# Layer 1 attention values: projected by the tensor engine from the transposed context, in place of a raw context load with Wv folded into Wo

A Trainium2 kernel in raw Bass, reviewed for correctness before it was run.

## The reference

~~~python
import numpy as np
import jax
import jax.numpy as jnp
def _softmax(x, axis=-1):
    return jax.nn.softmax(x, axis=axis)
def _gelu(x):
    return jax.nn.gelu(x, approximate=True)
def _silu(x):
    return jax.nn.silu(x)
def _sigmoid(x):
    return jax.nn.sigmoid(x)
def _layernorm(x, axis=-1, eps=1e-05):
    m = jnp.mean(x, axis=axis, keepdims=True)
    v = jnp.var(x, axis=axis, keepdims=True)
    return (x - m) / jnp.sqrt(v + eps)
def _scatter_add(tgt, idx, src, axis=0):
    return tgt.at[idx].add(src)
def _segment_sum(src, seg, n):
    return jax.ops.segment_sum(src, seg, n)
kernel_name = 'mk_flamingo_gated_d2_seqx_r8_ba69bd'
def setup_inputs(seed: int=0):
    np.random.seed(seed)
    _w = jnp.asarray
    def _rec_inputs():
        import jax
        import jax.numpy as jnp
        _rk = jax.random.key(seed)
        x = -0.0002928 + 1 * jax.random.normal(jax.random.fold_in(_rk, 1), (128, 64, 128), jnp.float32)
        _lenS = 64 - jax.random.randint(jax.random.fold_in(_rk, 7), (128,), 0, max(1, 64 // 4) + 1, jnp.int32)
        _lenS2 = 64 - jax.random.randint(jax.random.fold_in(_rk, 8), (128,), 0, max(1, 64 // 4) + 1, jnp.int32)
        _ctx_1024P = jax.random.normal(jax.random.fold_in(_rk, 11), (128, 16, 128), jnp.float32)
        _ctx_1024c = jax.random.dirichlet(jax.random.fold_in(_rk, 511), 0.3 * jnp.ones((16,), jnp.float32), (128, 64))
        _ctx_1024t = jnp.einsum('bsk,bkd->bsd', _ctx_1024c, _ctx_1024P)
        _ctx_1024t = _ctx_1024t * jax.lax.rsqrt(jnp.mean(jnp.square(_ctx_1024t)) + 1e-12) * 0.953939
        ctx_1024 = -1.39393e-06 + 0.999914 * (_ctx_1024t + 0.3 * jax.random.normal(jax.random.fold_in(_rk, 611), (128, 64, 128), jnp.float32))
        _validS = jnp.arange(64)[None, :] < _lenS[:, None]
        _validS2 = jnp.arange(64)[None, :] < _lenS2[:, None]
        _causal = jnp.tril(jnp.ones((64, 64), dtype=bool))
        mask_Bx1x1xS2_if1 = jnp.where(jnp.ones((128, 1, 1, 64), dtype=bool), 1, 0).astype(jnp.int32)
        _g = jax.random.normal(jax.random.fold_in(_rk, 9001), (2, 2), jnp.float32)
        _g = jnp.sign(_g) * jnp.maximum(jnp.abs(_g), 1.0) + (_g == 0) * 1.0
        g_xattn = _g[0]
        g_ffn = _g[1]
        return (x, ctx_1024, mask_Bx1x1xS2_if1, g_xattn, g_ffn)
    x, ctx_1024, mask_Bx1x1xS2_if1, g_xattn, g_ffn = _rec_inputs()
    def _L0_xattn_setup():
        import jax, jax.numpy as jnp
        import numpy as np
        D_MODEL = 128
        N_HEADS = 16
        D_K = D_MODEL // N_HEADS
        WINDOW = 128
        NEG = -1000000000.0
        key = jax.random.key(seed)
        ks = jax.random.split(key, 11)
        B, S = (2, 256)
        scale = 1.0 / np.sqrt(D_MODEL)
        inp = {'Q': jax.random.normal(ks[0], (B, S, D_MODEL), jnp.float32), 'K': jax.random.normal(ks[1], (B, S, D_MODEL), jnp.float32), 'V': jax.random.normal(ks[2], (B, S, D_MODEL), jnp.float32), 'Wq': jax.random.normal(ks[3], (D_MODEL, D_MODEL), jnp.float32) * scale, 'bq': jnp.zeros((D_MODEL,), jnp.float32), 'Wk': jax.random.normal(ks[4], (D_MODEL, D_MODEL), jnp.float32) * scale, 'bk': jnp.zeros((D_MODEL,), jnp.float32), 'Wv': jax.random.normal(ks[5], (D_MODEL, D_MODEL), jnp.float32) * scale, 'bv': jnp.zeros((D_MODEL,), jnp.float32), 'Wo': jax.random.normal(ks[6], (D_MODEL, D_MODEL), jnp.float32) * scale, 'bo': jnp.zeros((D_MODEL,), jnp.float32)}
        return inp
    _L0_xattn_all = _L0_xattn_setup()
    _L0_xattn_in = {k: v for k, v in _L0_xattn_all.items() if k in ('Wq', 'bq', 'Wk', 'bk', 'Wv', 'bv', 'Wo', 'bo')}
    del _L0_xattn_all
    def _L0_ffn_setup():
        import jax, jax.numpy as jnp
        import numpy as np
        B, S, D, F, E, K = (4, 256, 128, 512, 8, 2)
        key = jax.random.key(seed)
        ks = jax.random.split(key, 6)
        std = 0.02
        x = jax.random.normal(ks[0], (B, S, D), dtype=jnp.float32)
        router_w = jax.random.normal(ks[1], (E, D), dtype=jnp.float32) * std
        W1 = jax.random.normal(ks[2], (E, D, F), dtype=jnp.float32) * std
        b1 = jnp.zeros((E, F), dtype=jnp.float32)
        W2 = jax.random.normal(ks[3], (E, F, D), dtype=jnp.float32) * std
        b2 = jnp.zeros((E, D), dtype=jnp.float32)
        return {'x': x, 'router_w': router_w, 'W1': W1, 'b1': b1, 'W2': W2, 'b2': b2}
    _L0_ffn_all = _L0_ffn_setup()
    _L0_ffn_in = {k: v for k, v in _L0_ffn_all.items() if k in ('router_w', 'W1', 'b1', 'W2', 'b2')}
    del _L0_ffn_all
    def _L1_xattn_setup():
        import jax, jax.numpy as jnp
        import numpy as np
        EMBED = 128
        HEADS = 16
        HEAD_DIM = EMBED // HEADS
        B, S = (4, 256)
        key = jax.random.key(seed)
        ks = jax.random.split(key, 8)
        values = jax.random.normal(ks[0], (B, S, EMBED), dtype=jnp.float32)
        keys_in = jax.random.normal(ks[1], (B, S, EMBED), dtype=jnp.float32)
        query = jax.random.normal(ks[2], (B, S, EMBED), dtype=jnp.float32)
        mask = jnp.ones((B, 1, 1, S), dtype=jnp.int32)
        sc = 1.0 / np.sqrt(HEAD_DIM)
        Wv = jax.random.normal(ks[3], (HEAD_DIM, HEAD_DIM), dtype=jnp.float32) * sc
        Wk = jax.random.normal(ks[4], (HEAD_DIM, HEAD_DIM), dtype=jnp.float32) * sc
        Wq = jax.random.normal(ks[5], (HEAD_DIM, HEAD_DIM), dtype=jnp.float32) * sc
        Wo = jax.random.normal(ks[6], (EMBED, EMBED), dtype=jnp.float32) * (1.0 / np.sqrt(EMBED))
        bo = jnp.zeros((EMBED,), dtype=jnp.float32)
        return {'values': values, 'keys': keys_in, 'query': query, 'mask': mask, 'Wv': Wv, 'Wk': Wk, 'Wq': Wq, 'Wo': Wo, 'bo': bo}
    _L1_xattn_all = _L1_xattn_setup()
    _L1_xattn_in = {k: v for k, v in _L1_xattn_all.items() if k in ('Wv', 'Wk', 'Wq', 'Wo', 'bo')}
    del _L1_xattn_all
    def _L1_ffn_setup():
        import jax, jax.numpy as jnp
        import numpy as np
        D_MODEL = 128
        E = 4
        MIN_E = 1
        TH_LO = 0.5
        TH_HI = 2.0
        key = jax.random.key(seed)
        ks = jax.random.split(key, 12)
        B, N, D, H = (4, 256, D_MODEL, 2 * D_MODEL)
        s = 0.02
        return {'x': jax.random.normal(ks[0], (B, N, D), dtype=jnp.float32), 'gate_w': jax.random.normal(ks[1], (D, E), dtype=jnp.float32) * s, 'gate_b': jnp.zeros((E,), dtype=jnp.float32), 'dp_w1': jax.random.normal(ks[2], (D, D // 2), dtype=jnp.float32) * s, 'dp_b1': jnp.zeros((D // 2,), dtype=jnp.float32), 'dp_w2': jax.random.normal(ks[3], (D // 2, 1), dtype=jnp.float32) * s, 'dp_b2': jnp.zeros((1,), dtype=jnp.float32), 'ew1': jax.random.normal(ks[4], (E, D, H), dtype=jnp.float32) * s, 'eb1': jnp.zeros((E, H), dtype=jnp.float32), 'ew2': jax.random.normal(ks[5], (E, H, D), dtype=jnp.float32) * s, 'eb2': jnp.zeros((E, D), dtype=jnp.float32)}
    _L1_ffn_all = _L1_ffn_setup()
    _L1_ffn_in = {k: v for k, v in _L1_ffn_all.items() if k in ('gate_w', 'gate_b', 'dp_w1', 'dp_b1', 'dp_w2', 'dp_b2', 'ew1', 'eb1', 'ew2', 'eb2')}
    del _L1_ffn_all
    return {'x': x, 'ctx_1024': ctx_1024, 'mask_Bx1x1xS2_if1': mask_Bx1x1xS2_if1, 'g_xattn': g_xattn, 'g_ffn': g_ffn, 'L0_xattn_Wq': _L0_xattn_in['Wq'], 'L0_xattn_bq': _L0_xattn_in['bq'], 'L0_xattn_Wk': _L0_xattn_in['Wk'], 'L0_xattn_bk': _L0_xattn_in['bk'], 'L0_xattn_Wv': _L0_xattn_in['Wv'], 'L0_xattn_bv': _L0_xattn_in['bv'], 'L0_xattn_Wo': _L0_xattn_in['Wo'], 'L0_xattn_bo': _L0_xattn_in['bo'], 'L0_ffn_router_w': _L0_ffn_in['router_w'], 'L0_ffn_W1': _L0_ffn_in['W1'], 'L0_ffn_b1': _L0_ffn_in['b1'], 'L0_ffn_W2': _L0_ffn_in['W2'], 'L0_ffn_b2': _L0_ffn_in['b2'], 'L1_xattn_Wv': _L1_xattn_in['Wv'], 'L1_xattn_Wk': _L1_xattn_in['Wk'], 'L1_xattn_Wq': _L1_xattn_in['Wq'], 'L1_xattn_Wo': _L1_xattn_in['Wo'], 'L1_xattn_bo': _L1_xattn_in['bo'], 'L1_ffn_gate_w': _L1_ffn_in['gate_w'], 'L1_ffn_gate_b': _L1_ffn_in['gate_b'], 'L1_ffn_dp_w1': _L1_ffn_in['dp_w1'], 'L1_ffn_dp_b1': _L1_ffn_in['dp_b1'], 'L1_ffn_dp_w2': _L1_ffn_in['dp_w2'], 'L1_ffn_dp_b2': _L1_ffn_in['dp_b2'], 'L1_ffn_ew1': _L1_ffn_in['ew1'], 'L1_ffn_eb1': _L1_ffn_in['eb1'], 'L1_ffn_ew2': _L1_ffn_in['ew2'], 'L1_ffn_eb2': _L1_ffn_in['eb2']}
def reference(x, ctx_1024, mask_Bx1x1xS2_if1, g_xattn, g_ffn, L0_xattn_Wq, L0_xattn_bq, L0_xattn_Wk, L0_xattn_bk, L0_xattn_Wv, L0_xattn_bv, L0_xattn_Wo, L0_xattn_bo, L0_ffn_router_w, L0_ffn_W1, L0_ffn_b1, L0_ffn_W2, L0_ffn_b2, L1_xattn_Wv, L1_xattn_Wk, L1_xattn_Wq, L1_xattn_Wo, L1_xattn_bo, L1_ffn_gate_w, L1_ffn_gate_b, L1_ffn_dp_w1, L1_ffn_dp_b1, L1_ffn_dp_w2, L1_ffn_dp_b2, L1_ffn_ew1, L1_ffn_eb1, L1_ffn_ew2, L1_ffn_eb2):
    import jax
    import jax.numpy as jnp
    def _L0_xattn_ref(Q, K, V, Wq, bq, Wk, bk, Wv, bv, Wo, bo):
        import jax, jax.numpy as jnp
        import numpy as np
        D_MODEL = 128
        N_HEADS = 16
        D_K = D_MODEL // N_HEADS
        WINDOW = 128
        NEG = -1000000000.0
        B, S, _ = Q.shape
        q = Q @ Wq + bq
        k = K @ Wk + bk
        v = V @ Wv + bv
        q = q.reshape(B, S, N_HEADS, D_K).transpose(0, 2, 1, 3)
        k = k.reshape(B, S, N_HEADS, D_K).transpose(0, 2, 1, 3)
        v = v.reshape(B, S, N_HEADS, D_K).transpose(0, 2, 1, 3)
        scores = jnp.einsum('bhqd,bhkd->bhqk', q, k) / jnp.sqrt(jnp.float32(D_K))
        rel = jnp.arange(S)[None, :] - jnp.arange(S)[:, None]
        win = (rel >= -WINDOW) & (rel <= WINDOW)
        scores = jnp.where(win[None, None], scores, NEG)
        probs = jax.nn.softmax(scores, axis=-1)
        out = jnp.einsum('bhqk,bhkd->bhqd', probs, v)
        out = out.transpose(0, 2, 1, 3).reshape(B, S, D_MODEL)
        return out @ Wo + bo
    def _L0_ffn_ref(x, router_w, W1, b1, W2, b2):
        import jax, jax.numpy as jnp
        import numpy as np
        B, S, D, F, E, K = (4, 256, 128, 512, 8, 2)
        logits = jnp.einsum('bsd,ed->bse', x, router_w)
        probs = jax.nn.softmax(logits, axis=-1)
        top_p, top_i = jax.lax.top_k(probs, K)
        top_p = top_p / (jnp.sum(top_p, axis=-1, keepdims=True) + 1e-08)
        out = jnp.zeros_like(x)
        for e in range(E):
            w_e = jnp.sum(jnp.where(top_i == e, top_p, 0.0), axis=-1)
            h = jax.nn.gelu(jnp.einsum('bsd,df->bsf', x, W1[e]) + b1[e])
            y = jnp.einsum('bsf,fd->bsd', h, W2[e]) + b2[e]
            out = out + w_e[..., None] * y
        return out
    def _L1_xattn_ref(values, keys, query, mask, Wv, Wk, Wq, Wo, bo):
        import jax, jax.numpy as jnp
        import numpy as np
        EMBED = 128
        HEADS = 16
        HEAD_DIM = EMBED // HEADS
        B, S = (4, 256)
        n = query.shape[0]
        vl, kl, ql = (values.shape[1], keys.shape[1], query.shape[1])
        h, d = (HEADS, HEAD_DIM)
        v = values.reshape(n, vl, h, d)
        k = keys.reshape(n, kl, h, d)
        q = query.reshape(n, ql, h, d)
        v = jnp.einsum('nlhd,ed->nlhe', v, Wv)
        k = jnp.einsum('nlhd,ed->nlhe', k, Wk)
        q = jnp.einsum('nlhd,ed->nlhe', q, Wq)
        energy = jnp.einsum('nqhd,nkhd->nhqk', q, k)
        energy = jnp.where(mask == 0, jnp.float32(-1e+20), energy)
        attn = jax.nn.softmax(energy / jnp.sqrt(jnp.float32(EMBED)), axis=3)
        out = jnp.einsum('nhql,nlhd->nqhd', attn, v).reshape(n, ql, h * d)
        return out @ Wo.T + bo
    def _L1_ffn_ref(x, gate_w, gate_b, dp_w1, dp_b1, dp_w2, dp_b2, ew1, eb1, ew2, eb2):
        import jax, jax.numpy as jnp
        import numpy as np
        D_MODEL = 128
        E = 4
        MIN_E = 1
        TH_LO = 0.5
        TH_HI = 2.0
        B, N, D = x.shape
        xf = x.reshape(B * N, D)
        T = B * N
        h = jax.nn.relu(xf @ dp_w1 + dp_b1)
        entropy = jax.nn.softplus(h @ dp_w2 + dp_b2)[:, 0]
        norm = jnp.clip((entropy - TH_LO) / (TH_HI - TH_LO), 0.0, 1.0)
        k_tok = jnp.clip(jnp.round(MIN_E + norm * (E - MIN_E)).astype(jnp.int32), MIN_E, E)
        logits = xf @ gate_w + gate_b
        top_logits, top_idx = jax.lax.top_k(logits, E)
        pos = jnp.arange(E)
        sel = pos[None, :] < k_tok[:, None]
        masked = jnp.where(sel, top_logits, -jnp.inf)
        w_top = jax.nn.softmax(masked, axis=-1)
        dense_w = jnp.zeros((T, E), dtype=xf.dtype).at[jnp.arange(T)[:, None], top_idx].set(w_top)
        hid = jax.nn.relu(jnp.einsum('td,edh->teh', xf, ew1) + eb1[None, :, :])
        y = jnp.einsum('teh,ehd->ted', hid, ew2) + eb2[None, :, :]
        out = jnp.einsum('te,ted->td', dense_w, y)
        return out.reshape(B, N, D)
    x = x + jnp.tanh(g_xattn[0]) * _L0_xattn_ref(_layernorm(x, axis=-1), ctx_1024, ctx_1024, L0_xattn_Wq, L0_xattn_bq, L0_xattn_Wk, L0_xattn_bk, L0_xattn_Wv, L0_xattn_bv, L0_xattn_Wo, L0_xattn_bo)
    x = x + jnp.tanh(g_ffn[0]) * _L0_ffn_ref(_layernorm(x, axis=-1), L0_ffn_router_w, L0_ffn_W1, L0_ffn_b1, L0_ffn_W2, L0_ffn_b2)
    x = x + jnp.tanh(g_xattn[1]) * _L1_xattn_ref(ctx_1024, ctx_1024, _layernorm(x, axis=-1), mask_Bx1x1xS2_if1, L1_xattn_Wv, L1_xattn_Wk, L1_xattn_Wq, L1_xattn_Wo, L1_xattn_bo)
    x = x + jnp.tanh(g_ffn[1]) * _L1_ffn_ref(_layernorm(x, axis=-1), L1_ffn_gate_w, L1_ffn_gate_b, L1_ffn_dp_w1, L1_ffn_dp_b1, L1_ffn_dp_w2, L1_ffn_dp_b2, L1_ffn_ew1, L1_ffn_eb1, L1_ffn_ew2, L1_ffn_eb2)
    return x
_drawn_inputs = setup_inputs
def setup_inputs(seed=0):
    import zlib
    import numpy as np
    out = dict(_drawn_inputs(seed))
    spreads = {'g_ffn': (-1.0, 0.6),
     'L0_xattn_bq': (0.0, 0.373),
     'L0_xattn_bk': (0.0, 0.8),
     'L0_xattn_bv': (0.0, 0.1),
     'L0_xattn_bo': (0.0, 0.1),
     'L0_ffn_b1': (0.0, 0.575),
     'L0_ffn_b2': (0.0, 0.1),
     'L1_xattn_bo': (0.0, 0.1),
     'L1_ffn_gate_b': (0.0, 0.1),
     'L1_ffn_dp_b1': (0.0, 0.1),
     'L1_ffn_eb1': (0.0, 0.55),
     'L1_ffn_eb2': (0.0, 0.1)}
    factors = {}
    for name, (base, spread) in spreads.items():
        noise = np.random.default_rng([zlib.crc32(name.encode()), seed]).standard_normal(out[name].shape)
        drawn = base * np.exp(spread * noise) if base else spread * noise
        out[name] = jnp.asarray(drawn.astype(out[name].dtype))
    for name, factor in factors.items():
        out[name] = (out[name] * factor).astype(out[name].dtype)
    return out
~~~

## The kernel before

This version passed the check below.

Parts that the change does not touch are left out, as marked.

~~~python
import numpy as np
import concourse.bass as bass
from concourse import mybir
from contextlib import ExitStack
F32 = mybir.dt.float32
F32R = mybir.dt.float32r
BF16 = mybir.dt.bfloat16
I32 = mybir.dt.int32
ALU = mybir.AluOpType
ACT = mybir.ActivationFunctionType
AX = mybir.AxisListType.X
P = 128
B, S, DM = 128, 64, 128
H, DK = 16, 8
TOK = B * S
TILES = TOK // P
GROUPS = TILES // 2
GT = 2 * P
VW = 2 * DK + 2
E0, F0 = 8, 512
FB0 = F0 // P
E1, F1 = 4, 256
FB1 = F1 // P
CH = 512
HD1 = DM // 2
ET = 256
NT = 2 * TOK // ET + E0
RE = TOK + ET
EPS = 1e-5
BIG = 3e38
NEG = -1e20
SCALES = (DK ** -0.5, DM ** -0.5)
ROUND = 12582912.0
C_ID, C_TRI, C_IND = 0, 128, 256
C_BLK = 384
C_QUAD = C_BLK + 4
C_DESC = C_QUAD + 4
C_BASE = C_DESC + E0
C_ROW = C_BASE + E0
C_THR = C_ROW + NT
C_TIE = C_THR + TOK // ET
C_ALL = C_TIE + E1 * E1
# ... lines 43 to 61 left out
SETUP, LATE = 16 * 8, 16 * 12
# ... lines 63 to 86 left out
def build(nc, A, out):
    with ExitStack() as ctx:
        def sb(name, shape, dt=F32):
            return ctx.enter_context(nc.sbuf_tensor(name, shape, dt))
        def sem(name):
            return ctx.enter_context(nc.semaphore(name))
        ps_s = ctx.enter_context(nc.psum_tensor("ps_s", [P, 4, 512], F32))
        ps_p = ctx.enter_context(nc.psum_tensor("ps_p", [P, 2, 512], F32))
        ps_m = ctx.enter_context(nc.psum_tensor("ps_m", [P, 2, 512], F32))
# ... lines 96 to 132 left out
        PT = [sb(f"PT{i}", [P, 512]) for i in range(4)]
        rden = sb("rden", [P, 2, 8, 2])
        On = [sb(f"On{i}", [P, 2, DM]) for i in range(2)]
        OT = [sb(f"OT{i}", [P, GT]) for i in range(2)]
# ... lines 137 to 189 left out
        EX = 2 * F0 + 2 * FB0 * ET
# ... lines 191 to 196 left out
        d_all = late(EX + (E0 + 4) * DM, TILES * E0).rearrange("p (t e) -> p t e", e=E0)
        assert TILES * S <= EX and EX + (E0 + 4) * DM + TILES * E0 <= TOK
        maskn = xn3T[0:2, 0:TILES * S].bitcast(I32).rearrange("b (t k) -> b t k", t=TILES)
        b1s = [sb(f"b1s{i}", [P, FB0]) for i in range(4)]
        ysb = [w1a[:, 2 * GT * i:2 * GT * (i + 1)].rearrange("p (s t d) -> p s t d", s=2, t=2) for i in range(2)]
        gi = [sb(f"gi{i}", [P, 4], I32) for i in range(2)]
        t1 = sb("t1", [P, 2, HD1])
        t2 = sb("t2", [P, 2, HD1])
        z_all = sb("z_all", [P, TILES])
        gl = sb("gl", [P, TILES, E1])
        big = [Pr[i][:, 0:2, :].rearrange("p a (t e f) -> p (a t) e f", e=E1, f=E1) for i in range(2)]
        sel = Pr[0][:, 2, 0:TILES * E1].rearrange("p (t e) -> p t e", e=E1)
        we = sb("we", [P, TILES, E1])
        ent, ent2, gmx, kt = (sb(n, [P, TILES]) for n in ("ent", "ent2", "gmx", "kt"))
        hD = [Kbd[i][:, :, :, :].rearrange("p a b k -> p (a b k)").rearrange("p (f t) -> p f t", f=FB1)
              for i in range(2)]
        ctxv = [w2a[:, 4 * DM * i:4 * DM * (i + 1)] for i in range(2)]
        lists = nc.dram_tensor("lists", [E0 * RE, DM], F32, kind="Internal").ap()
        louts = nc.dram_tensor("louts", [NT * ET, DM], F32, kind="Internal").ap()
        ident = cst[:, C_ID:C_ID + P]
        blk, quad = cst[:, C_BLK:C_BLK + 4], cst[:, C_QUAD:C_QUAD + 4]
        desc = cst[:, C_DESC:C_DESC + E0]
        base = cst[:, C_BASE:C_BASE + E0]
        bank6, bank7 = ps_m[:, 0, :], ps_m[:, 1, :]
        lg_bank, kq_bank, rk_bank, v_bank = (ps_s[:, i, :] for i in range(4))
        setup_in, late_in, x_in0, x_in1, experts_in = (sem(n) for n in (
            "setup_in", "late_in", "x_in0", "x_in1", "experts_in"))
        ctx_in = [sem("ctx_in0"), sem("ctx_in1")]
        ctxv_in = [sem("ctxv_in0"), sem("ctxv_in1")]
        folded_done, folded_ready = sem("folded_done"), sem("folded_ready")
        tanh_done, consts_done, wo_scaled, bv_done, orow_done = (sem(n) for n in (
            "tanh_done", "consts_done", "wo_scaled", "bv_done", "orow_done"))
        lnq_st, lnq_mv, xn_ready = (sem(n) for n in ("lnq_st", "lnq_mv", "xn_ready"))
        lnf_st, lnf_mv, xn2_ready = (sem(n) for n in ("lnf_st", "lnf_mv", "xn2_ready"))
        ln_ve, ln_rs = sem("ln_ve"), sem("ln_rs")
        xt_done, kq_done, v_done, s_done, pt_done, pv_done = (sem(n) for n in (
            "xt_done", "kq_done", "v_done", "s_done", "pt_done", "pv_done"))
        ot_done, out_done, xt2_done, lg_done, rk_done = (sem(n) for n in (
            "ot_done", "out_done", "xt2_done", "lg_done", "rk_done"))
        xnT_ready, kq_ready, spread, v_ready = (sem(n) for n in ("xnT_ready", "kq_ready", "spread", "v_ready"))
        max_done, sub_done, exp_done, pt_ready = (sem(n) for n in ("max_done", "sub_done", "exp_done", "pt_ready"))
        rec_done, on_ready, ot_ready, xc_ready, x1_ready = (sem(n) for n in (
            "rec_done", "on_ready", "ot_ready", "xc_ready", "x1_ready"))
# ... lines 240 to 264 left out
        def jobs(bank, g):
            if bank == 6:
                found = [("OT", g.plus(-2)), ("OUT", g.plus(-2)), ("O1", g.plus(-1))]
            else:
                found = [("XT", g.plus(1)), ("XT2", g.plus(-3)), ("O0", g.plus(-1))]
            return [j for j in found if j[1].real()]
# ... lines 271 to 281 left out
        def scores_read(pe, g, q):
            pe.wait_ge(sub_done, (g if g.real() else Group(0, GROUPS - 1, g.layer)).count(4, q + 1))
        def steps(eng, layer, step):
            for s in range(-3, LOOP0):
# ... lines 286 to 288 left out
                step(Group(u, LOOP0 + 1, layer))
            for s in range(LOOP1, GROUPS + 4):
                step(Group(0, s, layer))
        def sl(t, n=1):
            return slice(t, t + n) if isinstance(t, int) else bass.ds(t, n)
        block = ctx.enter_context(nc.Block())
        @block.sync
        def _(sp):
            def load_ctx(g):
                if g.layer == 0:
                    wait(sp, v_done, g.count(1, -1))
                else:
                    sp.wait_ge(spread, g.count(2, -2))
                sp.dma_start(ctxg[g.par][:, :, :, :].rearrange("p b i k -> p (b i k)"),
                             A["ctxT"][:, sl(g.at(2 * GT), 2 * GT)]).then_inc(ctx_in[g.par], 16)
                if g.layer == 1:
                    sp.wait_ge(v_ready, g.count(1, -1))
                    for i in range(2):
                        sp.dma_start(ctxv[g.par][S * i:S * i + S, :].rearrange("k (b d) -> k b d", b=4),
                                     A["ctx"][sl(g.at(4), 4), :, :].rearrange("b k d -> k b d")).then_inc(ctxv_in[g.par], 16)
            xv = A["x"].rearrange("(t p) d -> p t d", p=P)
            sp.dma_start(x[:, 0:8, :], xv[:, 0:8, :]).then_inc(x_in0, 16)
            for dst, src in ((cst[:, :], A["consts"]), (gates[:, :], A["gates"].partition_broadcast(P)),
                             (wo[0][:, :], A["L0_xattn_Wo"]), (bcol[:, :], A["bcol"]),
                             (bo[0][:, :], A["L0_xattn_bo"].partition_broadcast(P)), (wk[0][:, :], A["L0_xattn_Wk"]),
                             (wq[0][:, :], A["L0_xattn_Wq"]), (wv[0][:, :], A["L0_xattn_Wv"])):
                sp.dma_start(dst, src).then_inc(setup_in, 16)
            for par in range(2):
                load_ctx(Group(0, par, 0))
            sp.dma_start(x[:, 8:TILES, :], xv[:, 8:TILES, :]).then_inc(x_in1, 16)
            for dst, src in ((wr0[:, :], A["wr0"]), (maskn, A["mask"].rearrange("(t b) k -> b t k", b=2)),
                             (bo[1][:, :], A["L1_xattn_bo"].partition_broadcast(P)), (wo[1][:, :], A["wo1"]),
                             (wq[1][:, :], A["wq1"]), (wk[1][:, :], A["wk1"]), (wv[1][:, :], A["wv1"]),
                             (wr1[:, :], A["wr1"]),
                             (gb1[:, :], A["L1_ffn_gate_b"].partition_broadcast(P)),
                             (db1[:, :], A["L1_ffn_dp_b1"].partition_broadcast(P)),
                             (dw2[:, :], A["dw2"].partition_broadcast(P)),
                             (db2[:, :], A["L1_ffn_dp_b2"].partition_broadcast(P))):
                sp.dma_start(dst, src).then_inc(late_in, 16)
            def step(g):
                if g.plus(2).real() and (g.layer or not isinstance(g.u, int) or g.k >= 0):
                    load_ctx(g.plus(2))
                if g.layer == 0 and isinstance(g.u, int) and g.k == 0:
                    for dst, src in ((w1a[:, :].rearrange("p (e f) -> p e f", e=E0), A["L0_ffn_W1"].rearrange("e d f -> d e f")),
                                     (w2a[:, :].rearrange("p (e f d) -> p (e f) d", e=E0, f=FB0),
                                      A["L0_ffn_W2"].rearrange("e (f p) d -> p (e f) d", p=P)),
                                     (b1a[:, :], A["b1a"]),
                                     (b2a, A["b2a"].partition_broadcast(P)),
                                     (c1[:, :], A["c1"]),
                                     (c2[:, :, :].rearrange("p e d -> p (e d)"), A["c2"].partition_broadcast(P))):
                        sp.dma_start(dst, src).then_inc(experts_in, 16)
            steps(sp, 0, step)
            sp.wait_ge(cnti_ready, 1)
            for e in range(E0):
                n = sp.value_load(cnti[0:1, e:e + 1], min_val=0, max_val=TOK)
                sp.dma_start(lists[bass.ds(n + e * RE, ET), :].rearrange("(p b) d -> p (b d)", p=P),
                             zero[:, :]).then_inc(zeros_in, 16)
            sp.wait_ge(zeros_in, 16 * E0)
            sp.wait_ge(plan_ready, 1)
            sp.wait_ge(scattered, 16 * 8 * (TILES // 4))
            def load_rows(u, k):
                wait(sp, et_done, at(u, k, 1, -3, 4))
                r = sp.value_load(tri_row[0:1, sl(at(u, k, per=4))], min_val=0, max_val=E0 * RE - ET)
                sp.dma_start(xin[k % 4], lists[bass.ds(r, ET), :].rearrange("(t p) d -> p t d", p=P)).then_inc(
                    rows_in[k % 4], 16)
            for k in range(4):
                load_rows(0, k)
            with sp.Fori(1, NT // 4) as u:
                for k in range(4):
                    load_rows(u, k)
            sp.wait_ge(yo_ready, NT)
            for dst, src in ((v1.rearrange("p (e f) -> p e f", e=E1), A["L1_ffn_ew1"].rearrange("e d f -> d e f")),
                             (v2.rearrange("p (e f d) -> p (e f) d", e=E1, f=FB1),
                              A["L1_ffn_ew2"].rearrange("e (f p) d -> p (e f) d", p=P))):
                sp.dma_start(dst, src).then_inc(v_in, 16)
            steps(sp, 1, step)
            ov = out.rearrange("(t p) d -> p t d", p=P)
            def store_out(c):
                sp.wait_ge(acc_y, c * (4 * E1) + 4 * E1)
                sp.dma_start(ov[:, sl(c * 4, 4), :], x[:, sl(c * 4, 4), :]).then_inc(out_st, 16)
            with sp.Fori(0, TILES // 4) as c:
                store_out(c)
            sp.wait_ge(out_st, 16 * (TILES // 4))
        @block.gpsimd
        def _(pool):
# ... lines 374 to 393 left out
            def spread_keys(g):
# ... lines 395 to 397 left out
                else:
                    pool.wait_ge(ctx_in[g.par], g.half_count())
                    keys = ctxg[g.par][:, :, 0, :]
                wait(pool, s_done, g.count(4, -4))
                nc.gpsimd.tensor_tensor(Kbd[g.par][:, :, :, :], keys.unsqueeze(2).to_broadcast([P, 4, 4, S]),
                                        blk.unsqueeze(1).unsqueeze(3).to_broadcast([P, 4, 4, S]), ALU.mult).then_inc(spread, 1)
            def spread_queries(g):
                pool.wait_ge(kq_ready, g.count(1, 1))
                nc.gpsimd.tensor_tensor(qT[g.par][:, :, :], kq[:, 1, :].unsqueeze(1).to_broadcast([P, 4, GT]),
                                        quad.unsqueeze(2).to_broadcast([P, 4, GT]), ALU.mult).then_inc(spread, 1)
            def scatter(g, slot):
                pool.wait_ge(pos_ready, g.block(1))
# ... lines 410 to 500 left out
        def _(act):
# ... lines 502 to 505 left out
            def heads_out(g):
                act.wait_ge(ot_done, g.count(1, 1))
                wait(act, out_done, g.count(1, -1))
                copy(OT[g.par][:, :], bank6[:, 0:GT]).then_inc(ot_ready, 1)
            def tokens_in(g):
                act.wait_ge(xt_done, g.count(1, 1))
# ... lines 512 to 517 left out
            def exps(g, q):
                act.wait_ge(sub_done, g.count(4, q + 1))
                nc.scalar.activation(Pr[g.par][:, q, :], Pr[g.par][:, q, :], ACT.Exp,
                                     scale=SCALES[g.layer]).then_inc(exp_done, 1)
            def keys_queries(g):
                act.wait_ge(kq_done, g.count(1, 1))
                wait(act, spread, g.count(2, 0))
                if g.layer == 0:
                    copy(kq[:, 0, :], kq_bank[:, 0:GT], bcol[:, 1:2])
                    copy(kq[:, 1, :], kq_bank[:, GT:2 * GT], bcol[:, 0:1]).then_inc(kq_ready, 1)
                else:
                    copy(kq[:, 1, :], kq_bank[:, GT:2 * GT]).then_inc(kq_ready, 1)
            def values(g):
                if g.layer == 0:
                    act.wait_ge(v_done, g.count(1, 1))
                    v = v_bank.rearrange("p (b j c) -> p b j c", b=4, j=8)
                else:
                    act.wait_ge(ctxv_in[g.par], g.u * 32 + 32 * (g.k // 2 + 1))
                    v = ctxv[g.par].rearrange("p (b j c) -> p b j c", b=4, j=8)
                wait(act, pv_done, g.count(4, -4))
                for i in range(2):
                    r = slice(S * i, S * i + S)
                    c = slice(DK * i, DK * i + DK)
                    ins = copy(Vbd[g.par][r, :, :, c], v[r, :, :, c])
                ins.then_inc(v_ready, 1)
            def collect_rows(g):
                act.wait_ge(xn2_ready, g.count(2, 2))
                wait(act, scattered, g.block(0) * (16 * 8))
                for i in range(2):
                    copy(xs[:, 2 * i:2 * i + 2, :], xn2[i][:, :, :]).then_inc(xs_ready, 1)
            def tokens2(g):
                act.wait_ge(xt2_done, g.count(1, 1))
                wait(act, lg_done, g.count(1, -1))
                if g.layer == 1:
                    copy(xn3T[:, sl(g.at(GT), GT)], bank7[:, 0:GT])
                copy(xn2T[g.par][:, :], bank7[:, 0:GT]).then_inc(xn2T_ready, 1)
            def step(g):
# ... lines 555 to 567 left out
                for c in range(4):
                    if have(-1):
                        probs_out(g.plus(-1), c)
                    if have(0) and c in (1, 2):
                        exps(g, 1 + c)
                    if g.layer == 0 and g.par == 0 and have(-3) and c == 2:
# ... lines 574 to 630 left out
        def _(dve):
            V = nc.vector
# ... lines 633 to 636 left out
            def statistics(g, slot, s_st, s_mv):
                carry(lambda: touch(slot), g.at())
                for j in range(2):
                    V.bn_stats(st[:, slot + j, :], flat(x[:, sl(g.at(2, j)), :])).then_inc(s_st, 1)
                dve.wait_ge(s_st, g.count(2, 2))
                carry(lambda: touch(slot + 1), g.at())
# ... lines 643 to 649 left out
            def statistics_in(g):
                if g.layer == 0:
                    if isinstance(g.u, int) and g.k in (0, 4):
                        dve.wait_ge(x_in0 if g.k == 0 else x_in1, 16)
                else:
                    dve.wait_ge(comb_done, g.at(2, 2))
# ... lines 656 to 674 left out
            def less_maximum(g, half):
                def view(ap):
                    return ap.rearrange("p (h k) -> p h k", k=S)
                def maximum(q):
                    dve.wait_ge(s_done, g.count(4, q + 1))
                    V.tensor_reduce(mx[g.par][:, q, :], view(ps_s[:, q, :]), AX, ALU.max).then_inc(max_done, 1)
                def subtract(q):
                    dve.wait_ge(max_done, g.count(4, q + 1))
                    wait(dve, pv_done, g.count(4, -4))
                    V.tensor_tensor(view(Pr[g.par][:, q, :]), view(ps_s[:, q, :]),
                                    mx[g.par][:, q, :].unsqueeze(2).to_broadcast([P, 8, S]),
                                    ALU.subtract).then_inc(sub_done, 1)
                for q in range(2 * half, 2 * half + 2):
                    maximum(q)
# ... lines 689 to 705 left out
            ROUTE = 15
# ... lines 707 to 713 left out
            def route_tops(g):
# ... lines 715 to 732 left out
                V.tensor_copy(d_all[:, sl(g.block(0) * 4, 4), :], dlt[:, :, :])
                V.tensor_copy(m2_all[:, sl(g.block(0) * 4, 4)], m2[:, :]).then_inc(place2, 1)
            def route_places(g):
                dve.wait_ge(rk_done, g.block(1))
# ... lines 737 to 752 left out
            def gate_logits(g):
# ... lines 754 to 762 left out
                dve.wait_ge(gate_step, g.at(2, 1))
                V.tensor_reduce(z_all[:, sl(g.at(2), 2)], t2[:, :, :], AX, ALU.add).then_inc(gate_step, 1)
            def combine(g):
                dve.wait_ge(gathered[g.par], g.u * 64 + 64 * (g.k // 2 + 1))
# ... lines 767 to 804 left out
            def layer1_constants():
                dve.wait_ge(late_in, LATE)
                V.tensor_scalar(negm[:, :, :], maskn, 0, NEG, ALU.is_equal, ALU.mult)
                V.tensor_scalar(wo[1][:, :], wo[1][:, :], tg[:, 1:2], None, ALU.mult).then_inc(wo_scaled, 1)
                V.tensor_scalar(orow[1][:, :], bo[1][:, :], tg[:, 1:2], None, ALU.mult).then_inc(orow_done, 1)
            for i in range(2):
# ... lines 811 to 827 left out
            dve.wait_ge(tanh_done, 1)
            V.tensor_scalar(wo[0][:, :], wo[0][:, :], tg[:, 0:1], None, ALU.mult).then_inc(wo_scaled, 1)
            dve.wait_ge(bv_done, 1)
            V.scalar_tensor_tensor(orow[0][:, :], bo[0][:, :], tg[:, 0:1], bank6[:, 0:DM],
# ... lines 832 to 880 left out
            def stage_w2(u, k, e):
                wait(dve, y_done, at(u, k, 1, -1, 4))
                V.tensor_copy(w2s[k % 2], w2a[:, bass.ds(e * F0, F0)]).then_inc(w2_ready, 1)
            def rows_turned(u, k):
                dve.wait_ge(xinTh_ready, at(u, k, 1, 1, 4))
                V.tensor_tensor(xinTl[k % 2], ps_p[:, k % 2, 0:ET], xinTh[k % 2].bitcast(F32), ALU.subtract).then_inc(xinT_ready, 1)
            def rows_made(u, k):
# ... lines 888 to 891 left out
                V.tensor_tensor(yo[i], ps_m[:, i, 0:ET].rearrange("p (t d) -> p t d", t=2),
                                b2s[k % 4].unsqueeze(1).to_broadcast([P, 2, DM]), ALU.add).then_inc(yo_ready, 1)
            def tile_step(u, k, first=False, more=True):
                if more:
                    e = expert_of(u, k + 1)
# ... lines 897 to 902 left out
            dve.wait_ge(experts_in, 16 * 6)
            tile_step(0, -1, first=True)
            tile_step(0, 0, first=True)
            for k in range(1, 4):
                tile_step(0, k)
            with dve.Fori(1, NT // 4 - 1) as u:
                for k in range(4):
                    tile_step(u, k)
            for k in range(NT - 4, NT - 1):
                tile_step(0, k)
            tile_step(0, NT - 1, more=False)
            tile_step(0, NT, more=False)
            dve.wait_ge(folded_done, 2)
            V.tensor_copy(wo[1][:, :], bank6[:, 0:DM])
            V.tensor_copy(wq[1][:, :], bank6[:, DM:2 * DM]).then_inc(folded_ready, 1)
            steps(dve, 1, step)
            link = chain(ent_step, 0)
            dve.wait_ge(gate_step, 2 * GROUPS)
            link(V.tensor_scalar(ent[:, :], z_all[:, :], db2[:, 0:1], None, ALU.add))
            link(V.scalar_tensor_tensor(ent2[:, :], ent[:, :], -1.0, ent[:, :], ALU.mult, ALU.max))
            link = chain(gates_step, 0)
            def be(ap):
                return ap.unsqueeze(2).to_broadcast([P, TILES, E1])
            link(V.tensor_reduce(gmx[:, :], gl[:, :, :], AX, ALU.max))
            link(V.tensor_tensor(we[:, :, :], gl[:, :, :], be(gmx[:, :]), ALU.subtract))
            other = gl[:, :, :].unsqueeze(2).to_broadcast([P, TILES, E1, E1])
            own = gl[:, :, :].unsqueeze(3).to_broadcast([P, TILES, E1, E1])
# ... lines 930 to 951 left out
            def add_expert(u, e):
                wait(dve, acc_y, u * 16 + 4 * e)
                for t in range(4):
                    tile = flat(x[:, sl(u * 4 + t), :])
                    V.scalar_tensor_tensor(tile, c2[:, e, :], flat(we[:, sl(u * 4 + t), e:e + 1]), tile,
                                           ALU.mult, ALU.add).then_inc(acc_b, 1)
                dve.wait_ge(y1_done, u * 4 + (e + 1))
                for t in range(4):
                    tile = flat(x[:, sl(u * 4 + t), :])
                    dve.wait_ge(acc_b, u * 16 + (4 * e + t + 1))
                    V.scalar_tensor_tensor(tile, ps_p[:, e % 2, DM * t:DM * (t + 1)], flat(we[:, sl(u * 4 + t), e:e + 1]), tile,
                                           ALU.mult, ALU.add).then_inc(acc_y, 1)
            with dve.Fori(0, TILES // 4) as u:
# ... lines 965 to 967 left out
        def _(pe):
            mm, turn = nc.tensor.matmul, nc.tensor.transpose
            def heads_turned(g):
                bank_free(pe, 6, g.plus(2), "OT")
                pe.wait_ge(on_ready, g.count(2, 2))
                for t in range(2):
                    ins = turn(bank6[:, P * t:P * t + P], On[g.par][:, t, :], ident)
                ins.then_inc(ot_done, 1)
            def scores(g, q):
                if q == 0:
                    if g.plus(-4).real():
                        pe.wait_ge(lg_read, g.plus(-4).count(1, 1))
                    pe.wait_ge(spread, g.count(2, 2))
                elif q == 2:
                    if g.layer == 0 and g.par and g.plus(-4).real():
                        pe.wait_ge(rank_read, g.plus(-4).block(1))
                    if g.layer == 0:
                        pe.wait_ge(v_ready, g.count(1, 1))
                    else:
                        pe.wait_ge(sub_done, g.count(4, 0))
                if g.layer == 1:
                    if q % 2 == 0:
                        carry(lambda: mm(ps_s[:, q, 0:1], ones[:, :], ones[:, 0:1], start=True, stop=True,
                                         skip_group_check=True), g.at())
                    mm(ps_s[:, q, :].rearrange("p (t h k) -> p t h k", t=2, h=4), ind[:, :],
                       negm[:, sl(g.at(2), 2), :].unsqueeze(2).to_broadcast([2, 2, 4, S]),
                       start=True, stop=False, skip_group_check=True)
                for b in range(4):
                    ins = mm(ps_s[S * (b % 2):S * (b % 2) + S, q, GT * (b // 2):GT * (b // 2) + GT],
                             qT[g.par][:, q, S * b:S * b + S], Kbd[g.par][:, b, :, :].rearrange("p h k -> p (h k)"),
                             start=(g.layer == 0), stop=True, skip_group_check=True)
                ins.then_inc(s_done, 1)
            def tokens_turned(g):
                bank_free(pe, 7, g.plus(-1), "XT")
# ... lines 1002 to 1005 left out
            def project_out(g):
                bank_free(pe, 6, g.plus(2), "OUT")
                pe.wait_ge(ot_ready, g.count(1, 1))
                for t in range(2):
                    ins = mm(bank6[:, P * t:P * t + P], OT[g.par][:, P * t:P * t + P], wo[g.layer][:, :], start=True, stop=True)
                ins.then_inc(out_done, 1)
            def probs_turned(g, c):
# ... lines 1013 to 1020 left out
            def probs_by_values(g, c):
                pr, half = c // 2, c % 2
                if half == 0:
                    bank_free(pe, 6 if pr else 7, g.plus(1), f"O{pr}")
                pe.wait_ge(pt_ready, g.count(4, c + 1))
                pe.wait_ge(v_ready, g.count(1, 1))
                for i in range(4):
                    j = 4 * half + i
                    ins = mm((bank7, bank6)[pr][:, 2 * VW * j:2 * VW * (j + 1)].rearrange("p (b c) -> p b c", b=2),
                             PT[c][:, P * i:P * i + P], Vbd[g.par][:, 2 * pr:2 * pr + 2, j, :], start=True, stop=True)
                ins.then_inc(pv_done, 1)
            def keys_queries(g):
                wait(pe, sub_done, g.count(4, -2))
                if g.layer == 0:
                    pe.wait_ge(ctx_in[g.par], g.half_count())
                    mm(kq_bank[:, 0:GT], wk[0][:, :], ctxg[g.par][:, :, 0, :], start=True, stop=True)
                pe.wait_ge(xnT_ready, g.count(1, 1))
                mm(kq_bank[:, GT:2 * GT], wq[g.layer][:, :], xnT[g.par][:, :], start=True, stop=True).then_inc(kq_done, 1)
            def values(g):
                wait(pe, sub_done, g.count(4, 0))
                for b in range(4):
                    ins = mm(v_bank[:, P * b:P * b + P],
                             ctxg[g.par][:, b, :, :].rearrange("p i k -> p (i k)"), wv[0][:, :],
                             start=True, stop=True)
                ins.then_inc(v_done, 1)
            def tokens2_turned(g):
                bank_free(pe, 7, g.plus(3), "XT2")
                pe.wait_ge(xn2_ready, g.count(2, 2))
                for t in range(2):
                    ins = turn(bank7[:, P * t:P * t + P], xn2[g.par][:, t, :], ident)
                ins.then_inc(xt2_done, 1)
            def logits(g):
                scores_read(pe, g.plus(3), 0)
                pe.wait_ge(xn2T_ready, g.count(1, 1))
                w = (wr0, wr1)[g.layer]
                n = w.shape[1]
                for t in range(2):
                    ins = mm(lg_bank[:, n * t:n * t + n], xn2T[g.par][:, P * t:P * t + P], w[:, :], start=True, stop=True)
                ins.then_inc(lg_done, 1)
            def ranks(g):
# ... lines 1061 to 1063 left out
                o = rk_bank[:, 0:4 * E0].rearrange("p (t e) -> p t e", t=4)
                mm(o, tri[:, :], hotb[:, :, :], start=True, stop=False, skip_group_check=True)
                for i in range(1, 4):
                    mm(o[:, i:, :], ones[:, :], hotb[:, 0:4 - i, :], start=False, stop=False, skip_group_check=True)
                mm(o, ones[:, :], seenb[:, :].unsqueeze(1).to_broadcast([P, 4, E0]), start=False, stop=True,
                   skip_group_check=True).then_inc(rk_done, 1)
            def step(g):
                def have(d):
                    return g.plus(d).real()
                if g.layer == 0 and isinstance(g.u, int) and g.k == 3:
                    pe.wait_ge(late_in, LATE)
                p = g.plus(-1)
# ... lines 1076 to 1089 left out
                    keys_queries(g.plus(1))
                if have(-3):
                    logits(g.plus(-3))
                if have(-1):
                    probs_turned(p, 0)
                if have(-2):
                    project_out(g.plus(-2))
                if have(-1):
                    probs_turned(p, 1)
                    probs_by_values(p, 0)
                    probs_turned(p, 2)
                    probs_by_values(p, 1)
                if g.layer == 0 and have(1):
                    values(g.plus(1))
                if have(-1):
                    probs_turned(p, 3)
                    probs_by_values(p, 2)
                    probs_by_values(p, 3)
                if g.layer == 0 and g.par == 0 and have(-3):
                    ranks(g.plus(-3))
            pe.wait_ge(setup_in, SETUP)
            pe.wait_ge(wo_scaled, 1)
            mm(bank6[:, 0:DM], bcol[:, 2:3].to_broadcast([P, P]), wo[0][:, :], start=True, stop=True).then_inc(bv_done, 1)
            pe.wait_ge(orow_done, 1)
            pe.wait_ge(consts_done, 1)
            steps(pe, 0, step)
            pe.wait_ge(seen_ready, TILES // 4)
            mm(bank6[:, 0:E0], ones[:, :], seenb[:, :], start=True, stop=True).then_inc(cnt_done, 1)
            def rows_turned(u, k):
                i = k % 2
# ... lines 1120 to 1124 left out
            def hidden(u, k):
# ... lines 1126 to 1129 left out
                for f in range(FB0):
                    o = ps_s[:, 2 * i + f // 2, ET * (f % 2):ET * (f % 2 + 1)]
                    w = slice(P * f, P * f + P)
                    mm(o, w1h[i][:, w], xinTh[i], start=True, stop=False, skip_group_check=True)
                    mm(o, w1h[i][:, w], xinTl[i], start=False, stop=False, skip_group_check=True)
                    ins = mm(o, w1l[i][:, w], xinTh[i], start=False, stop=True, skip_group_check=True)
                    if f % 2:
                        ins.then_inc(h_done, 1)
            def rows_made(u, k):
# ... lines 1139 to 1142 left out
                for t in range(2):
                    for f in range(FB0):
                        ins = mm(ps_m[:, i, P * t:P * t + P], hT[i][:, f, P * t:P * t + P], w2s[i][:, P * f:P * f + P],
                                 start=(f == 0), stop=(f == FB0 - 1))
                ins.then_inc(y_done, 1)
# ... lines 1148 to 1154 left out
                    rows_made(u, k - 1)
            pe.wait_ge(cnti_ready, 1)
            pe.wait_ge(xn2T_ready, GROUPS)
            for k in range(-1, 4):
                tile_step(0, k)
            with pe.Fori(1, NT // 4 - 1) as u:
                for k in range(4):
                    tile_step(u, k)
            for k in range(NT - 4, NT + 1):
                tile_step(0, k)
            pe.wait_ge(yo_ready, NT)
            pe.wait_ge(wo_scaled, 2)
            mm(bank6[:, 0:DM], wv[1][:, :], wo[1][:, :], start=True, stop=True).then_inc(folded_done, 1)
            mm(bank6[:, DM:2 * DM], wq[1][:, :], wk[1][:, :], start=True, stop=True).then_inc(folded_done, 1)
            pe.wait_ge(folded_ready, 1)
            steps(pe, 1, step)
            def hidden1(u, k):
                e, c = k % E1, k // E1
                if e == 0:
                    pe.wait_ge(x_split, u * 4 + (2 * c + 2))
                for f in range(FB1):
                    n = 2 * k + f
                    wait(pe, relu_done, u * (4 * E1) + (n - 3))
                    w = slice(F1 * e + P * f, F1 * e + P * f + P)
                    mm(ps_s[:, n % 4, :], v1h[:, w], xh[c % 2], start=True, stop=False)
                    mm(ps_s[:, n % 4, :], v1h[:, w], xl[c % 2], start=False, stop=False)
                    mm(ps_s[:, n % 4, :], v1l[:, w], xh[c % 2], start=False, stop=True).then_inc(h1_done, 1)
            def rows1(u, k):
                e = k % E1
                pe.wait_ge(relu_done, u * (4 * E1) + (2 * k + 2))
                wait(pe, acc_y, u * (8 * E1) + 4 * (k - 1))
                for t in range(4):
                    for f in range(FB1):
                        c = (e * FB1 + f) * P
                        ins = mm(ps_p[:, k % 2, P * t:P * t + P], hD[k % 2][:, f, P * t:P * t + P], v2[:, c:c + P],
                                 start=(f == 0), stop=(f == FB1 - 1))
                ins.then_inc(y1_done, 1)
# ... lines 1192 to 1207 left out
def kernel(**inputs):
    import concourse.bacc as bacc
    from concourse.bass_utils import run_bass_kernel_spmd
    f = {n: np.ascontiguousarray(v) for n, v in inputs.items()}
    def blocks(w):
        d = np.zeros((DM, DM), np.float32)
        for h in range(H):
            d[h * DK:(h + 1) * DK, h * DK:(h + 1) * DK] = w
        return d
    arrays = {n: f[n] for n in ("L0_xattn_Wq", "L0_xattn_Wk", "L0_xattn_Wv", "L0_xattn_Wo", "L0_xattn_bo", "L1_xattn_bo",
                                "L0_ffn_W1", "L0_ffn_W2", "L1_ffn_gate_b", "L1_ffn_dp_b1", "L1_ffn_dp_b2",
                                "L1_ffn_ew1", "L1_ffn_ew2")}
    arrays |= {
        "x": f["x"].reshape(TOK, DM),
        "ctxT": np.broadcast_to(f["ctx_1024"].transpose(2, 0, 1)[:, :, None, :], (DM, B, 2, S)).reshape(DM, 2 * TOK),
        "ctx": f["ctx_1024"],
        "mask": f["mask_Bx1x1xS2_if1"].reshape(B, S),
        "consts": constants(),
        "bcol": np.stack([f["L0_xattn_bq"], f["L0_xattn_bk"], f["L0_xattn_bv"]], 1),
        "gates": np.concatenate([f["g_xattn"], f["g_ffn"]]),
        "wq1": blocks(f["L1_xattn_Wq"]), "wk1": blocks(f["L1_xattn_Wk"]), "wv1": blocks(f["L1_xattn_Wv"]),
        "wo1": f["L1_xattn_Wo"].T,
        "wr0": f["L0_ffn_router_w"].T,
        "wr1": np.concatenate([f["L1_ffn_gate_w"], f["L1_ffn_dp_w1"]], 1),
        "dw2": f["L1_ffn_dp_w2"].reshape(-1),
        "b1a": f["L0_ffn_b1"].reshape(E0 * FB0, P).T,
        "b2a": f["L0_ffn_b2"].reshape(-1),
        "c1": f["L1_ffn_eb1"].reshape(E1 * FB1, P).T,
        "c2": f["L1_ffn_eb2"].reshape(-1),
    }
    arrays = {n: np.ascontiguousarray(v) for n, v in arrays.items()}
    nc = bacc.Bacc("TRN2", target_bir_lowering=False, num_devices=1)
    ins = {n: nc.dram_tensor(f"in_{n}", v.shape, mybir.dt.from_np(v.dtype), kind="ExternalInput").ap()
           for n, v in arrays.items()}
    out = nc.dram_tensor("out", (TOK, DM), F32, kind="ExternalOutput").ap()
# ... lines 1243 to 1246 left out
~~~

## The change

Layer 1 stops loading a second, untransposed copy of the context and stops folding its value weights into the output weights. It now builds V as layer 0 does. The tensor engine multiplies the resident `ctxg` block by `wv[g.layer]` into `v_bank`, and the scalar engine copies the head blocks into `Vbd`. This removes the `ctx` input, the `ctxv` views and their semaphores, and one fold matmul; `wv1` arrives transposed, and `ctxg` is released on `s_done` because the tensor engine now reads it too.

~~~diff
--- before.py
+++ after.py
@@ -209,9 +209,8 @@
         we = sb("we", [P, TILES, E1])
         ent, ent2, gmx, kt = (sb(n, [P, TILES]) for n in ("ent", "ent2", "gmx", "kt"))
         hD = [Kbd[i][:, :, :, :].rearrange("p a b k -> p (a b k)").rearrange("p (f t) -> p f t", f=FB1)
               for i in range(2)]
-        ctxv = [w2a[:, 4 * DM * i:4 * DM * (i + 1)] for i in range(2)]
         lists = nc.dram_tensor("lists", [E0 * RE, DM], F32, kind="Internal").ap()
         louts = nc.dram_tensor("louts", [NT * ET, DM], F32, kind="Internal").ap()
         ident = cst[:, C_ID:C_ID + P]
         blk, quad = cst[:, C_BLK:C_BLK + 4], cst[:, C_QUAD:C_QUAD + 4]
@@ -221,9 +220,8 @@
         lg_bank, kq_bank, rk_bank, v_bank = (ps_s[:, i, :] for i in range(4))
         setup_in, late_in, x_in0, x_in1, experts_in = (sem(n) for n in (
             "setup_in", "late_in", "x_in0", "x_in1", "experts_in"))
         ctx_in = [sem("ctx_in0"), sem("ctx_in1")]
-        ctxv_in = [sem("ctxv_in0"), sem("ctxv_in1")]
         folded_done, folded_ready = sem("folded_done"), sem("folded_ready")
         tanh_done, consts_done, wo_scaled, bv_done, orow_done = (sem(n) for n in (
             "tanh_done", "consts_done", "wo_scaled", "bv_done", "orow_done"))
         lnq_st, lnq_mv, xn_ready = (sem(n) for n in ("lnq_st", "lnq_mv", "xn_ready"))
@@ -297,16 +295,11 @@
             def load_ctx(g):
                 if g.layer == 0:
                     wait(sp, v_done, g.count(1, -1))
                 else:
-                    sp.wait_ge(spread, g.count(2, -2))
+                    sp.wait_ge(s_done, g.count(4, -4))
                 sp.dma_start(ctxg[g.par][:, :, :, :].rearrange("p b i k -> p (b i k)"),
                              A["ctxT"][:, sl(g.at(2 * GT), 2 * GT)]).then_inc(ctx_in[g.par], 16)
-                if g.layer == 1:
-                    sp.wait_ge(v_ready, g.count(1, -1))
-                    for i in range(2):
-                        sp.dma_start(ctxv[g.par][S * i:S * i + S, :].rearrange("k (b d) -> k b d", b=4),
-                                     A["ctx"][sl(g.at(4), 4), :, :].rearrange("b k d -> k b d")).then_inc(ctxv_in[g.par], 16)
             xv = A["x"].rearrange("(t p) d -> p t d", p=P)
             sp.dma_start(x[:, 0:8, :], xv[:, 0:8, :]).then_inc(x_in0, 16)
             for dst, src in ((cst[:, :], A["consts"]), (gates[:, :], A["gates"].partition_broadcast(P)),
                              (wo[0][:, :], A["L0_xattn_Wo"]), (bcol[:, :], A["bcol"]),
@@ -527,14 +520,10 @@
                     copy(kq[:, 1, :], kq_bank[:, GT:2 * GT], bcol[:, 0:1]).then_inc(kq_ready, 1)
                 else:
                     copy(kq[:, 1, :], kq_bank[:, GT:2 * GT]).then_inc(kq_ready, 1)
             def values(g):
-                if g.layer == 0:
-                    act.wait_ge(v_done, g.count(1, 1))
-                    v = v_bank.rearrange("p (b j c) -> p b j c", b=4, j=8)
-                else:
-                    act.wait_ge(ctxv_in[g.par], g.u * 32 + 32 * (g.k // 2 + 1))
-                    v = ctxv[g.par].rearrange("p (b j c) -> p b j c", b=4, j=8)
+                act.wait_ge(v_done, g.count(1, 1))
+                v = v_bank.rearrange("p (b j c) -> p b j c", b=4, j=8)
                 wait(act, pv_done, g.count(4, -4))
                 for i in range(2):
                     r = slice(S * i, S * i + S)
                     c = slice(DK * i, DK * i + DK)
@@ -911,11 +900,10 @@
             for k in range(NT - 4, NT - 1):
                 tile_step(0, k)
             tile_step(0, NT - 1, more=False)
             tile_step(0, NT, more=False)
-            dve.wait_ge(folded_done, 2)
-            V.tensor_copy(wo[1][:, :], bank6[:, 0:DM])
-            V.tensor_copy(wq[1][:, :], bank6[:, DM:2 * DM]).then_inc(folded_ready, 1)
+            dve.wait_ge(folded_done, 1)
+            V.tensor_copy(wq[1][:, :], bank6[:, 0:DM]).then_inc(folded_ready, 1)
             steps(dve, 1, step)
             link = chain(ent_step, 0)
             dve.wait_ge(gate_step, 2 * GROUPS)
             link(V.tensor_scalar(ent[:, :], z_all[:, :], db2[:, 0:1], None, ALU.add))
@@ -980,12 +968,9 @@
                     pe.wait_ge(spread, g.count(2, 2))
                 elif q == 2:
                     if g.layer == 0 and g.par and g.plus(-4).real():
                         pe.wait_ge(rank_read, g.plus(-4).block(1))
-                    if g.layer == 0:
-                        pe.wait_ge(v_ready, g.count(1, 1))
-                    else:
-                        pe.wait_ge(sub_done, g.count(4, 0))
+                    pe.wait_ge(v_ready, g.count(1, 1))
                 if g.layer == 1:
                     if q % 2 == 0:
                         carry(lambda: mm(ps_s[:, q, 0:1], ones[:, :], ones[:, 0:1], start=True, stop=True,
                                          skip_group_check=True), g.at())
@@ -1039,9 +1024,9 @@
             def values(g):
                 wait(pe, sub_done, g.count(4, 0))
                 for b in range(4):
                     ins = mm(v_bank[:, P * b:P * b + P],
-                             ctxg[g.par][:, b, :, :].rearrange("p i k -> p (i k)"), wv[0][:, :],
+                             ctxg[g.par][:, b, :, :].rearrange("p i k -> p (i k)"), wv[g.layer][:, :],
                              start=True, stop=True)
                 ins.then_inc(v_done, 1)
             def tokens2_turned(g):
                 bank_free(pe, 7, g.plus(3), "XT2")
@@ -1098,9 +1083,9 @@
                     probs_turned(p, 1)
                     probs_by_values(p, 0)
                     probs_turned(p, 2)
                     probs_by_values(p, 1)
-                if g.layer == 0 and have(1):
+                if have(1):
                     values(g.plus(1))
                 if have(-1):
                     probs_turned(p, 3)
                     probs_by_values(p, 2)
@@ -1163,10 +1148,9 @@
             for k in range(NT - 4, NT + 1):
                 tile_step(0, k)
             pe.wait_ge(yo_ready, NT)
             pe.wait_ge(wo_scaled, 2)
-            mm(bank6[:, 0:DM], wv[1][:, :], wo[1][:, :], start=True, stop=True).then_inc(folded_done, 1)
-            mm(bank6[:, DM:2 * DM], wq[1][:, :], wk[1][:, :], start=True, stop=True).then_inc(folded_done, 1)
+            mm(bank6[:, 0:DM], wq[1][:, :], wk[1][:, :], start=True, stop=True).then_inc(folded_done, 1)
             pe.wait_ge(folded_ready, 1)
             steps(pe, 1, step)
             def hidden1(u, k):
                 e, c = k % E1, k // E1
@@ -1219,14 +1203,13 @@
                                 "L1_ffn_ew1", "L1_ffn_ew2")}
     arrays |= {
         "x": f["x"].reshape(TOK, DM),
         "ctxT": np.broadcast_to(f["ctx_1024"].transpose(2, 0, 1)[:, :, None, :], (DM, B, 2, S)).reshape(DM, 2 * TOK),
-        "ctx": f["ctx_1024"],
         "mask": f["mask_Bx1x1xS2_if1"].reshape(B, S),
         "consts": constants(),
         "bcol": np.stack([f["L0_xattn_bq"], f["L0_xattn_bk"], f["L0_xattn_bv"]], 1),
         "gates": np.concatenate([f["g_xattn"], f["g_ffn"]]),
-        "wq1": blocks(f["L1_xattn_Wq"]), "wk1": blocks(f["L1_xattn_Wk"]), "wv1": blocks(f["L1_xattn_Wv"]),
+        "wq1": blocks(f["L1_xattn_Wq"]), "wk1": blocks(f["L1_xattn_Wk"]), "wv1": blocks(f["L1_xattn_Wv"]).T,
         "wo1": f["L1_xattn_Wo"].T,
         "wr0": f["L0_ffn_router_w"].T,
         "wr1": np.concatenate([f["L1_ffn_gate_w"], f["L1_ffn_dp_w1"]], 1),
         "dw2": f["L1_ffn_dp_w2"].reshape(-1),
~~~

## The check

The check is the build for the chip, then a run in the instruction-level simulator with its race detector on. The run must end, and the outputs must be finite and agree with the reference within bounds. The ways it can end:

A. it passes
B. a data race: two accesses to the same memory (SBUF, PSUM or DRAM) that nothing orders, a PSUM bank conflict among them
C. a semaphore race: a wait that different increments can meet, or an increment or clear that is not ordered with a wait and can change what the wait sees
D. deadlock or hang: instructions wait on each other for ever, whether the build finds the cycle, the simulator stops, or the run times out
E. NaN or inf turns up in an output or on the way
F. wrong values: finite, but they differ from the reference by more than the check allows
G. a read of memory that was never written or still holds another tile's data, or an access out of bounds
H. the build refuses the kernel: no space, an operand or instruction that the hardware rules do not allow, or a check of the builder such as low-precision accumulation
I. the chip stops the program with an error

## The review, before the run

Counts are read as `g.count(n, d)` = n·(global group index) + d. Every visible wait fits this reading. GROUPS is 32.

**ctxg, DMA write to PE read (least trusted).** SP writes `ctxg[g.par]` in `load_ctx` and signals `ctx_in[g.par]`. In layer 1 the only reader used to be the pool's `spread_keys`, which waits `ctx_in[g.par], g.half_count()`. Now PE `values(g)` reads it as well, and its only wait is `wait(pe, sub_done, g.count(4, 0))`.

In layer 0 the load is covered because `keys_queries(g)` runs first on PE and does `pe.wait_ge(ctx_in[g.par], g.half_count())`. That wait sits under `if g.layer == 0:`, and the change leaves it there. In layer 1, PE never waits on `ctx_in` in any code shown.

An indirect order would need some PE wait before `values(g+1)` in step g to depend on the load of g+1:
- `sub_done` ≥ 4g+4 covers the scores of group g, not the load of g+1.
- `scores(g, 0)` waits `spread` ≥ 2g+2, which is keys and queries up to group g. Keys of g+1 is increment 2g+3.
- PE first needs 2g+4 in `scores(g+1, 0)`, one step after `values(g+1)`.
- `xnT_ready` for g+1 comes from normalised x, behind the gathers and `combine`. The pool would have to issue gather g+1 after its `ctx_in` wait for g+1. A gather running ahead of use gives no such order.
- ACT `keys_queries(g+1)` waits `spread` ≥ 2g+2, again one group short.

The load of g+1 is issued after `s_done` ≥ 4g, the end of `scores(g-1)`. It probably lands before the matmul by time, so values may well be right, but nothing orders the two accesses. The Trainium skill's DMA page says that data has landed only once the full completion increment has arrived, and PE observes that increment neither directly nor through another engine. The first case is already layer 1 group 0 in step -1. The hidden head of PE `step` could hold a wait, but the old version had no use for one there.

**ctxg, reuse.** `sp.wait_ge(s_done, g.count(4, -4))` means that group g-2 is fully scored. Those scores waited `spread` 2(g-2)+2 and `v_ready` of g-2, so both the pool and PE reads are finished. Safe.

**v_bank (ps_s bank 3).** `values(g+1)` waits for all four subtractions of g, so DVE has left the bank. ACT waits `v_done`. `scores(g, 2)` waits `v_ready` of g before q=3 overwrites the bank. The dropped `sub_done` ≥ 4g wait is implied, because PE itself waited for it in `values(g)`. Safe.

**Vbd.** ACT still waits `pv_done, g.count(4, -4)` before rewriting. Safe.

**Counts.** `v_done` gains 32 increments in layer 1, and ACT's `g.count(1, 1)` carries the layer offset as `v_ready` already did. `folded_done` has one increment and a wait of 1. `ctxv_in` is removed on both sides.

**Deadlock.** Load g+2 waits for scores of g; values of g+1 wait for subtractions of g. Neither needs a later step, and the position matches layer 0. Safe.

**Fold.** `wq[1]` now goes to `bank6[:, 0:DM]` on both engines. `wo[1]` stays scaled in place, and PE still waits `wo_scaled, 2` before using it. Safe.

**Algebra.** The matmul gives ctx @ `wv1`; the reference needs ctx @ blocks(Wv)ᵀ; the host now passes `.T`, made contiguous later. The softmax-weighted sum then meets `wo1` = Woᵀ scaled by tanh. Correct, all in F32.

**Shapes and memory.** The stationary operand is [128, 128], the output is 128 columns per batch and 512 in all, exactly one bank. `wv[1]` was still live for the old fold just before layer 1; an alias later in layer 1 cannot be excluded from the shown text, but is unlikely.

Chances: A 14%, B 76%, C 2%, D 2%, E 1%, F 2%, G 2%, H 1%, I 0%.
Forecast: B.

## The result

The version failed with a data race.

~~~text
RaceCondition: Single-core race (core 0)
READ(ctxg0) without proper synchronization with prior op WRITE(ctxg0) that updates ctx_in0 to 272, but this READ only waited on ctx_in0 >= 256. The prior op is SDMA packets on HWDGE queue of SP (qSPDynamicHW) engines 0,1,2,3,4,5,6,7,8,9,10,11,12,13,14,15 (#141 on engine 0).
Prior Instruction I-412 :  SP DMACopy wait:S[s_done]>=124 out=[dt.float32@ctxg0_set:[[512, 128], [1, 512]]] in=[dt.float32@in_ctxT_set:[[16384, 128], [1, 512]]] queue=qSPDynamicHW mode=Copy oob_is_err=True cce_op=AluOpType.bypass single_packet=False ant_dge_precooked=True  update:S[ctx_in0]+=16
Current Instruction I-7750 :  PE Matmult wait:S[sub_done]>=128 out=[dt.float32@ps_s_set+1536:[[2048, 128], [1, 128]]] in=[dt.float32@wv1_set:[[128, 128], [1, 128]], dt.float32@ctxg0_set:[[512, 128], [1, 128]]] start_tensor_calc=True stop_tensor_calc=True tile_size=(128, 128) tile_position=(0, 0) 
~~~

## The repair

A later version passed the same check. Against the failing version:

~~~diff
--- before.py
+++ after.py
@@ -1017,18 +1017,19 @@
             def keys_queries(g):
                 wait(pe, sub_done, g.count(4, -2))
                 if g.layer == 0:
                     pe.wait_ge(ctx_in[g.par], g.half_count())
                     mm(kq_bank[:, 0:GT], wk[0][:, :], ctxg[g.par][:, :, 0, :], start=True, stop=True)
                 pe.wait_ge(xnT_ready, g.count(1, 1))
                 mm(kq_bank[:, GT:2 * GT], wq[g.layer][:, :], xnT[g.par][:, :], start=True, stop=True).then_inc(kq_done, 1)
             def values(g):
                 wait(pe, sub_done, g.count(4, 0))
+                pe.wait_ge(ctx_in[g.par], g.half_count())
                 for b in range(4):
                     ins = mm(v_bank[:, P * b:P * b + P],
                              ctxg[g.par][:, b, :, :].rearrange("p i k -> p (i k)"), wv[g.layer][:, :],
                              start=True, stop=True)
                 ins.then_inc(v_done, 1)
             def tokens2_turned(g):
                 bank_free(pe, 7, g.plus(3), "XT2")
                 pe.wait_ge(xn2_ready, g.count(2, 2))
                 for t in range(2):
~~~

## Why

**The lines.** The change makes `values(g)` on PE run in both layers (`if have(1):` in place of `if g.layer == 0 and have(1):`). Its matmul reads `ctxg[g.par]` with `wv[g.layer]`. Its only wait is `wait(pe, sub_done, g.count(4, 0))`, which protects the destination `v_bank` and says nothing about the source.

In layer 0 the source was covered elsewhere. `keys_queries(g)` runs earlier on PE and holds `pe.wait_ge(ctx_in[g.par], g.half_count())`, but under `if g.layer == 0:`. Before the change no layer 1 matmul shown read `ctxg`: the pool waited on `ctx_in` for the keys, and ACT waited on `ctxv_in` for the values. The change removed `ctxv_in` and gave PE no wait on `ctx_in` in its place.

**The arithmetic of the message.** There are 32 groups per layer, so layer 1 group 0 is global group 32.
- The write is `load_ctx` of that group: `s_done`, `g.count(4, -4)` = 4·32 − 4 = 124, as printed.
- The read is `values` of that group: `sub_done`, `g.count(4, 0)` = 4·32 = 128, as printed. Its operands, `wv1_set` and `ctxg0_set`, also name layer 1 and parity 0.
- Layer 0 makes 16 even loads of 16 each, so `ctx_in0` stands at 256 after them. PE's last wait on it is `keys_queries` of layer 0 group 30, for 256.
- The layer 1 load is the seventeenth and brings the semaphore to 272. PE had seen 256 only.

No other engine carried the 272 to PE before this point. The pool waits for it before `spread_keys`, but PE first needs that spread in `scores(g, 0)`, one step after `values(g)`.

**The repair.** Its one added line, `pe.wait_ge(ctx_in[g.par], g.half_count())` in `values`, makes PE wait for the load itself. It is a cure, since the wait holds the matmul back until the data has landed. The value cannot be met early by a later load on the same semaphore: in layer 1 the next load of that parity waits for `s_done` of the group now being read, whose scores need the pool's spread, and that in turn waited for `ctx_in`. In layer 0 the line repeats the wait already made in `keys_queries`. The repair has no other lines.

The other parts of the change (transposed `wv1`, the single fold into `wq[1]`, the release of `ctxg` on `s_done`, the `v_ready` wait in `scores`) are unchanged in the version that passed, so they are not the fault.

**Not settled.** One report is printed. The later layer 1 groups use the same code without the wait, but no report on them is shown. Whether the matmul would really have read old data in the simulator's timing, and so given wrong values, is not shown either.

## On a chip

Yes, it could do harm: nothing holds the matmul back until the DMA has landed, so a late load would let PE read what the slot held before, and give wrong values with no error. What the slot held is not certain, since parts of the expert phase between the layers are left out. This rests on the code and on the Trainium skill's page "DMA: Bandwidth & Descriptors", which says only the full completion count shows that all the data has landed. How often a chip would lose this race is not shown.

## The review in hindsight

The review was right in letter and in place. The step that decided it was to ask, for the new reader of `ctxg`, which wait covers the load: it found `pe.wait_ge(ctx_in[g.par], g.half_count())` under `if g.layer == 0:`. It then tried several indirect paths, most of them with numbers, above all that PE needs `spread` 2g+4 only in `scores(g+1, 0)`, after `values(g+1)`. It also named the first case, layer 1 group 0 in step -1, which is the one the tool reported. It left open that the part of PE `step` left out might hold a wait, and the run closed that. No real flaw shows.

## What to carry to other kernels

When a change gives a buffer a new reader on another engine, look for that engine's own wait on the load, or for a chain of waits that reaches it before the read. A wait on the destination bank does not by itself cover the source. When a path written for one mode is opened to another, check whether the waits it relied on sit in a neighbouring function under a condition for the old mode. When a load and its semaphore are deleted, list what each removed wait protected and find what now does so.
